# A change to a kernel

A Trainium2 kernel in Tile for eight cores. Each change is traced through the code before it is run; then its result is given, and at the end why.

## The inputs

From the reference program:

~~~python
kernel_name = 'mk_perceiver_d1_seqx_r2_18a80c'
~~~

The reference program's inputs, by name, type and shape, before any split over the cores:

~~~text
x: bfloat16 [4, 128, 512]
ctx_768: bfloat16 [4, 2048, 384]
L0_xattn_Wq: bfloat16 [512, 512]
L0_xattn_bq: bfloat16 [512]
L0_xattn_Wk: bfloat16 [384, 512]
L0_xattn_bk: bfloat16 [512]
L0_xattn_Wv: bfloat16 [384, 512]
L0_xattn_bv: bfloat16 [512]
L0_attn_W_dq: bfloat16 [512, 128]
L0_attn_W_uq: bfloat16 [128, 512]
L0_attn_q_ln_g: bfloat16 [128]
L0_attn_q_ln_b: bfloat16 [128]
L0_attn_W_dkv: bfloat16 [512, 128]
L0_attn_W_ukv: bfloat16 [128, 1024]
L0_attn_kv_ln_g: bfloat16 [128]
L0_attn_kv_ln_b: bfloat16 [128]
L0_attn_W_o: bfloat16 [512, 512]
L0_ffn_gate_w: bfloat16 [16, 512]
L0_ffn_bias_e: bfloat16 [16]
L0_ffn_up_w: bfloat16 [16, 256, 512]
L0_ffn_down_w: bfloat16 [16, 512, 256]
L0_ffn_shared_up: bfloat16 [1024, 512]
L0_ffn_shared_down: bfloat16 [512, 1024]
~~~

## The kernel

This version passes the check below.

~~~python
import concourse.bass as bass
from concourse import mybir
from concourse.replica_groups import get_hbm_peer
BF = mybir.dt.bfloat16
F32 = mybir.dt.float32
ALU = mybir.AluOpType
ACTF = mybir.ActivationFunctionType
AX = mybir.AxisListType
GROUPS = [list(range(8))]
EPS = 1e-5
NEG = -1.0e30
ALL = ("core_a", "core_b", "hbm")
PAIR = ("core_a", "core_b")
def input_shard_spec():
    return {
        "x": (PAIR, None, None),
        "ctx_768": (PAIR, "hbm", None),
        "L0_ffn_up_w": (ALL, None, None),
        "L0_ffn_down_w": (ALL, None, None),
        "L0_ffn_shared_up": (ALL, None),
        "L0_ffn_shared_down": (None, ALL),
    }
def kernel(tc, ins, outs):
    nc = tc.nc
    with (
        tc.sbuf_pool(name="wt", bufs=1) as wt,
        tc.sbuf_pool(name="wk", bufs=1) as wk,
        tc.psum_pool(name="ps", bufs=1) as ps,
    ):
        mlp = wt.tile([128, 3], F32, name="mlp")
        oTp = wt.tile([128, 3, 128], BF, name="oTp")
        every = [wt.tile([128, 8, 128], BF, name=f"every{h}") for h in range(2)]
        cwr = nc.dram_tensor("cwr", (2, 8, 64), BF, kind="Internal").ap()
        a2 = [wt.tile([128, 512], BF, name=f"a2{c}") for c in range(4)]
        fin = wt.tile([64, 8, 512], BF, name="fin")
        fin2 = wt.tile([16, 8, 512], BF, name="fin2")
        shared = [mlp[:], oTp[:], every[0][:], every[1][:], cwr[:, :, :], a2[0][:], a2[1][:], a2[2][:], a2[3][:], fin[:], fin2[:]]
        with (
            tc.collective(replica_groups=GROUPS, shared_outs=shared, sems=16) as cc,
            tc.manual_schedule(),
        ):
            _body(tc, nc, ins, outs[0], wt, wk, ps, cc, mlp, oTp, every, cwr, a2, fin, fin2)
def _body(tc, nc, ins, out, wt, wk, ps, cc, mlp, oTp, every, cwr, a2, fin, fin2):
    V, S, T, P, SP = nc.vector, nc.scalar, nc.tensor, nc.gpsimd, nc.sync
    def tp(shape, dt=BF):
        return ps.tile(shape, dt, name="tp", tag="tp", bufs=2)
    def pw(shape, dt=BF):
        return ps.tile(shape, dt, name="pw", tag="pw", bufs=2)
    def mm(shape, dt=F32):
        return ps.tile(shape, dt, name="mm", tag="mm", bufs=4)
    def sb(shape, dt, name):
        return wk.tile(shape, dt, name=name, tag=name, bufs=1)
    warm = wt.tile([128, 512], BF, name="warm")
    V.memset(warm[:], 0.0)
    def dummy(ap, n, w=512):
        for _ in range(n):
            T.matmul(ap, warm[:, 0:128], warm[:, 0:w], start=True, stop=True)
    mh = wt.tile([128, 2], F32, name="mh")
    V.memset(mh[:], -0.5)
    jnk = wt.tile([128, 2], F32, name="jnk")
    S.activation(jnk[:], mh[:], ACTF.Exp)
    dm = pw([128, 512], F32)
    dummy(dm[:], 7)
    ident = wt.tile([128, 128], BF, name="ident")
    P.memset(ident[:], 0.0)
    P.affine_select(out=ident[:], in_=ident[:], compare_op=ALU.not_equal, fill=1.0, base=0,
                    pattern=[[-1, 128]], channel_multiplier=1)
    onesr = wt.tile([1, 128], BF, name="onesr")
    P.memset(onesr[:], 1.0)
    ones1 = wt.tile([128, 128], BF, name="ones1")
    P.memset(ones1[:], 1.0)
    onesm = wt.tile([128, 128], BF, name="onesm")
    P.memset(onesm[:], 1.0 / 512.0)
    bqr = wt.tile([4, 128], BF, name="bqr")
    S.dma_start(out=bqr[:], in_=ins["L0_xattn_bq"][:].rearrange("(a p) -> a p", a=4))
    isel = wt.tile([128, 8, 64], BF, name="isel")
    pid = V.partition_id()
    half = pid % 2
    V.tensor_copy(isel[:, 0, :], ident[:, bass.ds(half * 64, 64)])
    S.copy(isel[:, 1, :], isel[:, 0, :])
    S.copy(isel[:, 2:4, :], isel[:, 0:2, :])
    S.copy(isel[:, 4:8, :], isel[:, 0:4, :])
    def load(name, shape, src, eng=SP):
        t = wt.tile(shape, BF, name=name)
        eng.dma_start(out=t[:], in_=src)
        return t
    cp = "(c p) h -> p c h"
    xb = load("xb", [128, 512], ins["x"][0])
    wkn = load("wkn", [128, 3, 512], ins["L0_xattn_Wk"][:, :].rearrange(cp, p=128))
    wq = load("wq", [128, 4, 512], ins["L0_xattn_Wq"][:, :].rearrange(cp, p=128))
    cv = ins["ctx_768"][0].rearrange("(j c p) d -> p j c d", p=128, c=2)
    ctxn = [load(f"ctxn{j}", [128, 2, 384], cv[:, j]) for j in range(4)]
    wv = load("wv", [128, 3, 512], ins["L0_xattn_Wv"][:, :].rearrange(cp, p=128))
    rows = wt.tile([1, 528], BF, name="rows")
    SP.dma_start(out=rows[:, 0:512], in_=ins["L0_xattn_bv"][:].rearrange("(a p) -> a p", a=1))
    wd = wt.tile([128, 4, 256], BF, name="wd")
    SP.dma_start(out=wd[:, :, 0:128], in_=ins["L0_attn_W_dq"][:, :].rearrange(cp, p=128))
    SP.dma_start(out=wd[:, :, 128:256], in_=ins["L0_attn_W_dkv"][:, :].rearrange(cp, p=128))
    vec = wt.tile([4, 128], BF, name="vec")
    for i, n in enumerate(["L0_attn_q_ln_g", "L0_attn_q_ln_b", "L0_attn_kv_ln_g", "L0_attn_kv_ln_b"]):
        SP.dma_start(out=vec[i : i + 1, :], in_=ins[n][:].rearrange("(a p) -> a p", a=1))
    won = load("won", [128, 4, 512], ins["L0_attn_W_o"][:, :].rearrange(cp, p=128))
    wun = wt.tile([128, 5, 512], BF, name="wun")
    SP.dma_start(out=wun[:, 4, :], in_=ins["L0_ffn_shared_up"][:, :])
    gw = load("gw", [16, 512], ins["L0_ffn_gate_w"][:, :])
    SP.dma_start(out=rows[:, 512:528], in_=ins["L0_ffn_bias_e"][:].rearrange("(a p) -> a p", a=1))
    SP.dma_start(out=wun[:, 0:4, :], in_=ins["L0_ffn_up_w"][:, :, :].rearrange("e (c p) d -> p (e c) d", p=128))
    mask4 = wt.tile([128, 4, 128], BF, name="mask4")
    P.memset(mask4[:], 0.0)
    P.affine_select(out=mask4[:], in_=mask4[:], compare_op=ALU.is_ge, fill=NEG, base=0,
                    pattern=[[0, 4], [-1, 128]], channel_multiplier=1)
    def ppow(out, in_):
        P.tensor_tensor(out, in_, mh[0 : out.shape[0], 0 : out.shape[-1]], ALU.pow)
    st = sb([128, 6], F32, "st")
    mv = sb([128, 2], F32, "mv")
    V.bn_stats(st[:], xb[:])
    V.bn_aggr(mv[:], st[:])
    ve = sb([128, 1], F32, "ve")
    V.tensor_scalar(ve[:], mv[:, 1:2], EPS, None, ALU.add)
    rstd = sb([128, 1], F32, "rstd")
    ppow(rstd[:], ve[:])
    oneh = wt.tile([4, 4, 128], BF, name="oneh")
    P.memset(oneh[:], 0.0)
    P.affine_select(out=oneh[:], in_=oneh[:], compare_op=ALU.not_equal, fill=1.0, base=0,
                    pattern=[[-1, 4], [0, 128]], channel_multiplier=1)
    qpad = wt.tile([128, 16, 64], BF, name="qpad")
    P.memset(qpad[:], 0.0)
    vaug = wt.tile([128, 16, 33], BF, name="vaug")
    P.memset(vaug[:, :, 32:33], 1.0)
    gs8 = wt.tile([64, 8], F32, name="gs8")
    P.memset(gs8[:], -1.0e30)
    xc = sb([128, 512], BF, "xc")
    V.tensor_scalar(xc[:], xb[:], mv[:, 0:1], None, ALU.subtract)
    drs = sb([128, 128], BF, "drs")
    V.tensor_scalar(drs[:], ident[:], rstd[:], None, ALU.mult)
    wkT = [wt.tile([128, 384], BF, name=f"wkT{hc}") for hc in range(4)]
    def prep_wk(hc, eng):
        t = mm([128, 3, 128], BF)
        for c in range(3):
            T.transpose(t[:, c, :], wkn[:, c, hc * 128 : (hc + 1) * 128], ident[:])
        eng(wkT[hc][:], t[:].rearrange("p a b -> p (a b)"))
    prep_wk(0, S.copy)
    prep_wk(1, S.copy)
    xnT = [sb([128, 2, 128], BF, f"xnT{h}") for h in range(2)]
    xt_l = []
    for h in range(2):
        t = tp([128, 2, 128], F32)
        for c in range(2):
            T.matmul(t[:, c, :], xc[:, (2 * h + c) * 128 : (2 * h + c + 1) * 128], drs[:], start=True, stop=True)
        xt_l.append(t)
    S.copy(xnT[0][:], xt_l[0][:])
    V.tensor_copy(xnT[1][:], xt_l[1][:])
    prep_wk(2, V.tensor_copy)
    prep_wk(3, S.copy)
    vt = mm([128, 4], BF)
    T.transpose(vt[:], bqr[:], ident[0:4, 0:4])
    bqT = wt.tile([128, 4], F32, name="bqT")
    S.copy(bqT[:], vt[:])
    q_ps = [pw([128, 2, 128], F32) for _ in range(2)]
    qT = [sb([128, 2, 128], BF, f"qT{h}") for h in range(2)]
    for hc in range(4):
        for ic in range(4):
            T.matmul(q_ps[hc // 2][:, hc % 2, :], wq[:, ic, hc * 128 : (hc + 1) * 128], xnT[ic // 2][:, ic % 2, :],
                     start=(ic == 0), stop=(ic == 3))
    for h in range(2):
        V.tensor_tensor(qT[h][:], q_ps[h][:], bqT[:, 2 * h : 2 * h + 2].unsqueeze(2).to_broadcast([128, 2, 128]), ALU.add)
    ctxT = [wt.tile([128, 2, 3, 128], BF, name=f"ctxT{j}") for j in range(4)]
    def prep_ctx(j, eng):
        t = (tp if j < 2 else pw)([128, 2, 3, 128])
        for k in range(2):
            for dc in range(3):
                T.transpose(t[:, k, dc, :], ctxn[j][:, k, dc * 128 : (dc + 1) * 128], ident[:])
        eng(ctxT[j][:], t[:])
    prep_ctx(0, S.copy)
    prep_ctx(1, V.tensor_copy)
    qk_ps = [mm([128, 128]), mm([128, 2, 128])]
    qkT = sb([128, 128], BF, "qkT")
    qkT2 = sb([128, 2, 128], BF, "qkT2")
    for c in (1, 2, 0):
        o = qk_ps[1][:, c - 1, :] if c else qk_ps[0][:]
        for hc in range(4):
            T.matmul(o, wkT[hc][:, c * 128 : (c + 1) * 128], qT[hc // 2][:, hc % 2, :], start=(hc == 0), stop=(hc == 3))
    V.tensor_scalar(qkT2[:], qk_ps[1][:], 512.0 ** -0.5, None, ALU.mult)
    S.mul(qkT[:], qk_ps[0][:], 512.0 ** -0.5)
    s_l = [mm([128, 4, 128]), mm([128, 4, 128])]
    def scores(j):
        for k in range(2):
            o = s_l[j // 2][:, 2 * (j % 2) + k, :]
            for dc in range(3):
                T.matmul(o, qkT2[:, dc - 1, :] if dc else qkT[:], ctxT[j][:, k, dc, :], start=(dc == 0), stop=(dc == 2))
    prep_ctx(2, S.copy)
    prep_ctx(3, V.tensor_copy)
    scores(0)
    scores(1)
    mx = sb([128, 2], F32, "mx")
    V.tensor_reduce(mx[:, 0:1], s_l[0][:].rearrange("p a b -> p (a b)"), AX.X, ALU.max)
    nm0 = sb([128, 1], F32, "nm0")
    V.tensor_scalar(nm0[:], mx[:, 0:1], -1.0, None, ALU.mult)
    scores(2)
    scores(3)
    V.tensor_reduce(mx[:, 1:2], s_l[1][:].rearrange("p a b -> p (a b)"), AX.X, ALU.max)
    ml = sb([128, 3], F32, "ml")
    V.tensor_scalar(ml[:, 0:1], mx[:, 1:2], -1.0, nm0[:], ALU.mult, ALU.min)
    b_ps = pw([128, 512], F32)
    T.matmul(b_ps[:], onesr[:], rows[:, 0:512], start=True, stop=True)
    cs = pw([128, 256], F32)
    for c in range(4):
        T.matmul(cs[:], onesm[:], wd[:, c, :], start=(c == 0), stop=(c == 3))
    xbv = sb([128, 512], F32, "xbv")
    l0 = sb([128, 1], F32, "l0")
    c0 = sb([128, 1], F32, "c0")
    pj = [sb([128, 4, 128], BF, f"pj{k}") for k in range(2)]
    pT = [sb([128, 4, 128], BF, f"pT{k}") for k in range(2)]
    S.activation(pj[0][:], s_l[0][:], ACTF.Exp, bias=nm0[:], accum_out=l0[:])
    S.activation(pj[1][:], s_l[1][:], ACTF.Exp, bias=ml[:, 0:1], accum_out=ml[:, 2:3])
    S.activation(c0[:], mx[:, 0:1], ACTF.Exp, bias=ml[:, 0:1])
    def turn_p(k):
        t = tp([128, 4, 128])
        for i in range(4):
            T.transpose(t[:, i, :], pj[k][:, i, :], ident[:])
        V.tensor_copy(pT[k][:], t[:])
    def weighted(o, k, dc):
        for i in range(4):
            T.matmul(o, ctxn[2 * k + i // 2][:, i % 2, dc * 128 : (dc + 1) * 128], pT[k][:, i, :], start=(i == 0), stop=(i == 3))
    o_0 = mm([128, 3, 128])
    turn_p(0)
    V.tensor_tensor(xbv[:], b_ps[:], xb[:], ALU.add)
    for dc in range(3):
        weighted(o_0[:, dc, :], 0, dc)
    V.tensor_tensor(ml[:, 1:2], l0[:], c0[:], ALU.mult)
    dc0 = sb([128, 128], BF, "dc0")
    V.tensor_scalar(dc0[:], ident[:], c0[:], None, ALU.mult)
    for arm in tc.SwitchCoreId([mybir.EngineType.Pool], n=128):
        pe = get_hbm_peer(arm.pa)
        cc.remote_dma(mlp[:], ml[:], remote_sem=cc.sems[0], pid=pe.peer_pid, routing_id=pe.peer_routing_id,
                      dma_engine_mask=pe.peer_dma_mask)
    cc.wait_inc(cc.sems[0], 16, acquire=[mlp[:]])
    csb = wt.tile([128, 256], BF, name="csb")
    S.copy(csb[:], cs[:])
    turn_p(1)
    c0_ps = pw([128, 128], F32)
    T.matmul(c0_ps[:], ones1[:], dc0[:], start=True, stop=True)
    c0b = sb([128, 128], F32, "c0b")
    S.copy(c0b[:], c0_ps[:])
    o_0s = sb([128, 3, 128], F32, "o_0s")
    V.tensor_tensor(o_0s[:], o_0[:], c0b[:].unsqueeze(1).to_broadcast([128, 3, 128]), ALU.mult)
    o_ps = [mm([128, 512]) for _ in range(3)]
    oT = sb([128, 3, 128], BF, "oT")
    for dc in range(3):
        weighted(o_ps[dc][:, 0:128], 1, dc)
        V.tensor_tensor(oT[:, dc, :], o_ps[dc][:, 0:128], o_0s[:, dc, :], ALU.add)
    lo = sb([128, 2], F32, "lo")
    V.tensor_tensor(lo[:, 0:1], ml[:, 1:2], ml[:, 2:3], ALU.add)
    nmn = sb([128, 1], F32, "nmn")
    ee = sb([128, 2], F32, "ee")
    V.tensor_tensor(nmn[:], ml[:, 0:1], mlp[:, 0:1], ALU.min)
    S.activation(ee[:, 0:1], ml[:, 0:1], ACTF.Exp, bias=nmn[:], scale=-1.0)
    S.activation(ee[:, 1:2], mlp[:, 0:1], ACTF.Exp, bias=nmn[:], scale=-1.0)
    V.tensor_tensor(lo[:, 1:2], mlp[:, 1:2], mlp[:, 2:3], ALU.add)
    wdc = wt.tile([128, 4, 256], BF, name="wdc")
    V.tensor_tensor(wdc[:], wd[:], csb[:].unsqueeze(1).to_broadcast([128, 4, 256]), ALU.subtract)
    lt = sb([128, 2], F32, "lt")
    V.tensor_tensor(lt[:], ee[:], lo[:], ALU.mult)
    V.tensor_tensor(lt[:, 0:1], lt[:, 0:1], lt[:, 1:2], ALU.add)
    V.reciprocal(lt[:, 0:1], lt[:, 0:1])
    V.tensor_scalar(ee[:], ee[:], lt[:, 0:1], None, ALU.mult)
    for arm in tc.SwitchCoreId([mybir.EngineType.Pool], n=128):
        pe = get_hbm_peer(arm.pa)
        cc.remote_dma(oTp[:], oT[:], remote_sem=cc.sems[1], pid=pe.peer_pid, routing_id=pe.peer_routing_id,
                      dma_engine_mask=pe.peer_dma_mask)
    cc.wait_inc(cc.sems[1], 16, acquire=[oTp[:]])
    wuq = wt.tile([128, 512], BF, name="wuq")
    wukv = wt.tile([128, 1024], BF, name="wukv")
    P.memset(wuq[0:1, 0:1], 0.0)
    P.memset(wukv[0:1, 0:1], 0.0)
    SP.dma_start(out=wuq[:], in_=ins["L0_attn_W_uq"][:, :])
    SP.dma_start(out=wukv[:], in_=ins["L0_attn_W_ukv"][:, :])
    wdn = wt.tile([128, 8, 256], BF, name="wdn")
    P.memset(wdn[0:1, 0, 0:1], 0.0)
    SP.dma_start(out=wdn[:], in_=ins["L0_ffn_down_w"][:, :, :].rearrange("e (c p) i -> p (e c) i", p=128))
    wsdn = wt.tile([128, 4, 128], BF, name="wsdn")
    P.memset(wsdn[0:1, 0, 0:1], 0.0)
    SP.dma_start(out=wsdn[:], in_=ins["L0_ffn_shared_down"][:, :].rearrange("(c p) i -> p c i", p=128))
    won2 = [wt.tile([128, 4, 2, 128], BF, name=f"won2{tt}") for tt in range(2)]
    def reorder(tt):
        for c in range(4):
            P.tensor_copy(won2[tt][:, c].rearrange("p u (s d) -> p u s d", s=4),
                          won[:, c, tt * 256 : tt * 256 + 256].rearrange("p (s u d) -> p u s d", s=4, u=2))
    reorder(0)
    reorder(1)
    vt = pw([128, 4])
    T.transpose(vt[:], vec[:], ident[0:4, 0:4])
    vecT = wt.tile([128, 4], F32, name="vecT")
    V.tensor_copy(vecT[:], vt[:])
    gwT = wt.tile([128, 4, 16], BF, name="gwT")
    def prep_gate():
        t = pw([128, 4, 16])
        for c in range(4):
            T.transpose(t[:, c, :], gw[:, c * 128 : (c + 1) * 128], ident[0:16, 0:16])
        S.mul(gwT[:], t[:], 0.5)
    biasb = wt.tile([64, 16], F32, name="biasb")
    def prep_bias():
        b_ps = tp([64, 16], F32)
        T.matmul(b_ps[:], onesr[:, 0:64], rows[:, 512:528], start=True, stop=True)
        V.tensor_scalar(biasb[:], b_ps[:], 0.5, None, ALU.add)
    upT = [wt.tile([128, 4, 128], BF, name=f"upT{i}") for i in range(5)]
    def prep_up(it, eng, bank=pw):
        t = bank([128, 4, 128])
        for c in range(4):
            T.transpose(t[:, c, :], wun[:, it, c * 128 : (c + 1) * 128], ident[:])
        eng(upT[it][:], t[:])
    prep_gate()
    prep_bias()
    x1 = sb([128, 512], BF, "x1")
    x1b = [x1[:, 256 * h : 256 * h + 256] for h in range(2)]
    for h in range(2):
        hs = slice(256 * h, 256 * h + 256)
        yo = mm([128, 256])
        for c in range(3):
            T.matmul(yo[:], oT[:, c, :], wv[:, c, hs], start=(c == 0), stop=(c == 2))
        V.scalar_tensor_tensor(xbv[:, hs], yo[:], ee[:, 0:1], xbv[:, hs], ALU.mult, ALU.add)
    prep_up(4, S.copy, tp)
    yp = [mm([128, 256]) for _ in range(2)]
    for h in range(2):
        hs = slice(256 * h, 256 * h + 256)
        for c in range(3):
            T.matmul(yp[h][:], oTp[:, c, :], wv[:, c, hs], start=(c == 0), stop=(c == 2))
        V.scalar_tensor_tensor(x1b[h], yp[h][:], ee[:, 1:2], xbv[:, hs], ALU.mult, ALU.add)
    woT = [[wt.tile([128, 512], BF, name=f"woT{a}{b}") for b in range(2)] for a in range(2)]
    woC = [[wt.tile([128, 512], BF, name=f"woC{a}{b}") for b in range(2)] for a in range(2)]
    wos = [wt.tile([128, 2], F32, name=f"wos{tt}") for tt in range(2)]
    def prep_wo(tt, u):
        t = pw([128, 4, 128])
        for c in range(4):
            T.transpose(t[:, c, :], won2[tt][:, c, u, :], ident[:])
        S.activation(woT[tt][u][:], t[:].rearrange("p a b -> p (a b)"), ACTF.Copy, accum_out=wos[tt][:, u : u + 1])
    def prep_wos(tt, eng):
        eng.tensor_scalar(wos[tt][:], wos[tt][:], 1.0 / 512.0, None, ALU.mult)
    def prep_woc(tt, u, eng):
        eng.tensor_scalar(woC[tt][u][:], woT[tt][u][:], wos[tt][:, u : u + 1], None, ALU.subtract)
    wosb = [wt.tile([128, 2], BF, name=f"wosb{b}") for b in range(2)]
    mvb = wt.tile([128, 1], BF, name="mvb")
    dnT = [wt.tile([128, 512], BF, name=f"dnT{i}") for i in range(5)]
    def prep_dn(it, eng, bank=pw):
        t = bank([128, 4, 128])
        for c in range(4):
            if it < 4:
                src = wdn[:, (it // 2) * 4 + c, (it % 2) * 128 : (it % 2 + 1) * 128]
            else:
                src = wsdn[:, c, :]
            T.transpose(t[:, c, :], src, ident[:])
        eng(dnT[it][:], t[:].rearrange("p a b -> p (a b)"))
    s_l2 = [mm([128, 4, 128]) for _ in range(2)]
    up0_ps = pw([128, 4, 128])
    for c in range(4):
        T.transpose(up0_ps[:, c, :], wun[:, 0, c * 128 : (c + 1) * 128], ident[:])
    x1T = [sb([128, 2, 128], BF, f"x1T{h}") for h in range(2)]
    stx = sb([128, 2, 6], F32, "stx")
    V.bn_stats(stx[:, 0, :], x1b[0])
    for h in range(2):
        t = tp([128, 2, 128])
        for c in range(2):
            T.transpose(t[:, c, :], x1[:, (2 * h + c) * 128 : (2 * h + c + 1) * 128], ident[:])
        (V.tensor_copy if h else S.copy)(x1T[h][:], t[:])
        if h == 0:
            up2_ps = pw([128, 4, 128])
            for c in range(4):
                T.transpose(up2_ps[:, c, :], wun[:, 2, c * 128 : (c + 1) * 128], ident[:])
    S.copy(upT[0][:], up0_ps[:])
    S.copy(upT[2][:], up2_ps[:])
    V.bn_stats(stx[:, 1, :], x1b[1])
    V.bn_aggr(mv[:], stx[:].rearrange("p a b -> p (a b)"))
    e1 = sb([128, 1], F32, "e1")
    z = tp([128, 256], F32)
    for c in range(4):
        T.matmul(z[:], x1T[c // 2][:, c % 2, :], wdc[:, c, :], start=(c == 0), stop=(c == 3))
    prep_wo(0, 0)
    prep_wo(0, 1)
    for b in range(2):
        T.matmul(s_l2[b][:], isel[:, 0:2, :], mask4[:], start=True, stop=False)
    prep_wo(1, 0)
    st2 = sb([128, 2, 6], F32, "st2")
    mv2 = sb([128, 2, 2], F32, "mv2")
    zn = sb([128, 2, 128], BF, "zn")
    V.bn_stats(st2[:, 0, :], z[:, 0:128])
    V.bn_stats(st2[:, 1, :], z[:, 128:256])
    V.bn_aggr(mv2[:, 0, :], st2[:, 0, :])
    V.tensor_scalar(e1[:], mv[:, 1:2], EPS, EPS, ALU.add, ALU.mult)
    V.bn_aggr(mv2[:, 1, :], st2[:, 1, :])
    va = sb([128, 2], F32, "va")
    V.tensor_scalar(va[:], mv2[:, :, 1], e1[:], None, ALU.add)
    co = sb([128, 2], F32, "co")
    ppow(co[:], va[:])
    x1c = sb([128, 512], BF, "x1c")
    for h in range(2):
        P.tensor_scalar(x1c[:, 256 * h : 256 * h + 256], x1b[h], mv[:, 0:1], None, ALU.subtract)
    for i in range(2):
        V.tensor_scalar(zn[:, i, :], z[:, i * 128 : (i + 1) * 128], mv2[:, i, 0:1], None, ALU.subtract)
    dq = sb([128, 64], BF, "dq")
    dk = sb([128, 128], BF, "dk")
    V.tensor_scalar(dq[:], isel[:, 0, :], co[:, 0:1], None, ALU.mult)
    V.tensor_scalar(dk[:], ident[:], co[:, 1:2], None, ALU.mult)
    tqw, tk = tp([128, 512], F32), tp([128, 128], F32)
    tq = tqw[:, 0:64]
    w11 = mm([128, 4, 128], BF)
    for c in range(4):
        T.transpose(w11[:, c, :], won2[1][:, c, 1, :], ident[:])
    up3_ps = mm([128, 4, 128], BF)
    for c in range(4):
        T.transpose(up3_ps[:, c, :], wun[:, 3, c * 128 : (c + 1) * 128], ident[:])
    T.matmul(tq, zn[:, 0, :], dq[:], start=True, stop=True)
    T.matmul(tk[:], zn[:, 1, :], dk[:], start=True, stop=True)
    ckT = sb([128, 128], BF, "ckT")
    cqT = sb([128, 64], BF, "cqT")
    V.tensor_scalar(cqT[:], tq, vecT[:, 0:1], vecT[:, 1:2], ALU.mult, ALU.add)
    V.tensor_copy(upT[3][:], up3_ps[:])
    S.activation(ckT[:], tk[:], ACTF.Identity, scale=vecT[:, 2:3], bias=vecT[:, 3:4])
    qh = [pw([128, 8, 64], F32), pw([128, 4, 64], F32)]
    dummy(qh[0][:].rearrange("p a b -> p (a b)"), 1)
    for a in range(2):
        for c in range(4):
            T.matmul(qh[a][:, c, :], wuq[:, c * 128 : (c + 1) * 128], cqT[:], start=True, stop=True)
    kp = [tp([128, 2, 128], F32), tp([128, 2, 128], F32)]
    for c in range(4):
        T.matmul(kp[c // 2][:, c % 2, :], wukv[:, c * 128 : (c + 1) * 128], ckT[:], start=True, stop=True)
    def st_mask(b):
        s_l2.append((tp if b else mm)([128, 4, 128], F32))
        T.matmul(s_l2[2 + b][:], mask4[:, 0, :], isel[:], start=True, stop=False)
    st_mask(0)
    kT = [sb([128, 2, 128], BF, f"kT{a}") for a in range(2)]
    def put_q(cpair, r, act=False):
        c0 = 2 * cpair
        dst = qpad[32 * r : 32 * r + 32, :, :].rearrange("p (c r) q -> p r c q", r=4)[:, r, c0 : c0 + 2]
        src = qh[r % 2][32 * r : 32 * r + 32, c0 : c0 + 2, :]
        if act:
            S.mul(dst, src, 32.0 ** -0.5)
        else:
            V.tensor_scalar(dst, src, 32.0 ** -0.5, None, ALU.mult)
    put_q(0, 1, True)
    for r in (0, 2, 3):
        put_q(0, r)
    S.copy(kT[0][:], kp[0][:])
    S.copy(kT[1][:], kp[1][:])
    put_q(1, 1, True)
    put_q(1, 3, True)
    put_q(1, 0)
    put_q(1, 2)
    S.activation(woT[1][1][:], w11[:].rearrange("p a b -> p (a b)"), ACTF.Copy, accum_out=wos[1][:, 1:2])
    prep_wos(0, P)
    P.tensor_copy(wosb[0][:], wos[0][:])
    P.tensor_copy(mvb[:], mv[:, 0:1])
    prep_woc(0, 0, P)
    prep_woc(0, 1, P)
    nmb = [sb([128, 4], BF, f"nmb{b}") for b in range(2)]
    pT2 = [sb([128, 4, 128], BF, f"pT2{b}") for b in range(2)]
    nmT = [sb([4, 128], BF, f"nmT{b}") for b in range(2)]
    for b in range(2):
        s_ps = s_l2[b]
        for k in range(4):
            s = 4 * b + k
            T.matmul(s_ps[:, k, :], qpad[:, 2 * s : 2 * s + 2, :], kT[b][:, k // 2, :], start=False, stop=(k == 3))
        V.tensor_reduce(nmb[b][:], s_ps[:], AX.X, ALU.max, negate=True)
        if b == 0:
            st_mask(1)
    def st_scores(b):
        for c in range(2):
            T.matmul(s_l2[2 + b][:, 2 * c : 2 * c + 2, :], kT[b][:, c, :], qpad[:, 4 * (2 * b + c) : 4 * (2 * b + c) + 4, :],
                     start=False, stop=False)
    def fold(b):
        for k in range(4):
            T.matmul(s_l2[2 + b][:, k, :], oneh[:, k, :], nmT[b][:], start=False, stop=(k == 3))
        S.activation(pT2[b][:], s_l2[2 + b][:], ACTF.Exp)
    v_ps = pw([128, 512], F32)
    T.matmul(v_ps[:], ckT[:], wukv[:, 512:1024], start=True, stop=True)
    st_scores(0)
    nt = tp([4, 128])
    T.transpose(nt[:], nmb[0][:], ident[:])
    S.copy(nmT[0][:], nt[:])
    S.copy(vaug[:, :, 0:32], v_ps[:].rearrange("p (h d) -> p h d", d=32))
    st_scores(1)
    nt = tp([4, 128])
    T.transpose(nt[:], nmb[1][:], ident[:])
    V.tensor_copy(nmT[1][:], nt[:])
    fold(0)
    xtw = [mm([128, 8, 64]), mm([128, 8, 64])]
    xt = [t[:, 0:2, :] for t in xtw]
    fold(1)
    prep_wos(1, V)
    P.tensor_copy(wosb[1][:], wos[1][:])
    prep_woc(1, 0, V)
    prep_woc(1, 1, V)
    prep_dn(4, V.tensor_copy)
    prep_dn(2, S.copy)
    av = [sb([128, 4, 32], BF, f"av{b}") for b in range(2)]
    avT = [sb([128, 2, 64], BF, f"avT{b}") for b in range(2)]
    def attend(b):
        a_ps = tp([128, 4, 33], F32)
        for k in range(4):
            for u in range(2):
                h0 = slice(64 * u, 64 * u + 64)
                T.matmul(a_ps[h0, k, :], pT2[b][:, k, h0], vaug[:, 2 * (4 * b + k) + u, :], start=True, stop=True)
        rl = sb([128, 4], F32, f"rl{b}")
        V.reciprocal(rl[:], a_ps[:, :, 32])
        return a_ps, rl
    def divide(b, a_ps, rl):
        V.tensor_tensor(av[b][:], a_ps[:, :, 0:32], rl[:].unsqueeze(2).to_broadcast([128, 4, 32]), ALU.mult)
    def turn(b):
        t = (mm if b else tp)([128, 128], BF)
        T.transpose(t[:], av[b][:].rearrange("p a b -> p (a b)"), ident[:])
        (S.copy if b else V.tensor_copy)(avT[b][:], t[:].rearrange("p (u q) -> p u q", u=2))
    def add_xt(b, h):
        for c in (2 * h, 2 * h + 1):
            for u in range(2):
                T.matmul(xt[h][:, c % 2, :], woC[b][u][:, 128 * c : 128 * c + 128], avT[b][:, u, :],
                         start=False, stop=(b == 1 and c % 2 == 1 and u == 1))
    at = [attend(0), attend(1)]
    divide(0, *at[0])
    divide(1, *at[1])
    prep_dn(0, S.copy)
    for h in range(2):
        T.matmul(xt[h], warm[:, 0:128], warm[:, 0:128], start=True, stop=False)
    for h in range(2):
        for c in range(2):
            T.matmul(xt[h][:, c, :], x1c[:, 256 * h + 128 * c : 256 * h + 128 * c + 128], isel[:, 0, :], start=False, stop=False)
    turn(0)
    turn(1)
    prep_up(1, V.tensor_copy)
    add_xt(0, 0)
    add_xt(0, 1)
    mine = [sb([128, 2, 64], BF, f"mine{h}") for h in range(2)]
    msq = [sb([128, 2, 64], BF, f"msq{h}") for h in range(2)]
    for h in range(2):
        add_xt(1, h)
        (V.tensor_copy if h else S.copy)(mine[h][:], xt[h])
        for c0, c1, sem in ((0, 2, 8),) if h else ((0, 1, 2), (1, 2, 14)):
            dst = every[h][:, :, 64 * c0 : 64 * c1]
            inc = cc.remote_dma_broadcast_einops(dst, mine[h][:, c0:c1, :].rearrange("p c q -> p (c q)"),
                                                 remote_sem=cc.sems[sem], repeat="R p f -> S p R f")
            cc.wait_inc(cc.sems[sem], inc, acquire=[dst])
    S.activation(msq[0][:], mine[0][:], ACTF.Square)
    V.tensor_tensor(msq[1][:], mine[1][:], mine[1][:], ALU.mult)
    prep_dn(1, S.copy)
    lg_ps = mm([64, 16])
    lg = lg_ps[:]
    for c in range(4):
        T.matmul(lg, mine[c // 2][:, c % 2, :], gwT[:, c, :], start=(c == 0), stop=(c == 3))
    mo = tp([64, 2], F32)
    var = mo[:, 1:2]
    T.matmul(mo[:, 0:1], isel[:, 0, :], mvb[:], start=True, stop=False)
    for b in range(2):
        for u in range(2):
            T.matmul(mo[:, 0:1], avT[b][:, u, :], wosb[b][:, u : u + 1], start=False, stop=(b == 1 and u == 1))
    for c in range(4):
        T.matmul(var, msq[c // 2][:, c % 2, :], onesm[:, 0:1], start=(c == 0), stop=(c == 3))
    ve3 = sb([64, 1], F32, "ve3")
    V.tensor_scalar(ve3[:], var, EPS, None, ALU.add)
    mb = sb([64, 1], F32, "mb")
    mean = sb([64, 1], F32, "mean")
    V.tensor_scalar(mb[:], mo[:, 0:1], ve3[:], None, ALU.mult)
    V.tensor_copy(mean[:], mo[:, 0:1])
    rr = sb([64, 1], F32, "rr")
    ppow(rr[:], ve3[:])
    sel = wt.tile([128, 112], BF, name="sel")
    P.memset(sel[:], 0.0)
    P.tensor_copy(sel[:, 48:64], ident[:, 0:16])
    for r in range(1, 8):
        P.tensor_tensor(sel[:, 48:64], sel[:, 48:64], ident[:, 16 * r : 16 * r + 16], ALU.add)
    prep_dn(3, V.tensor_copy)
    xs = mm([64, 4, 128], BF)
    for c in range(4):
        T.transpose(xs[:, c, :], mine[c // 2][:, c % 2, :], ident[:])
    sc0 = sb([64, 16], F32, "sc0")
    S.activation(sc0[:], lg, ACTF.Tanh, scale=rr[:])
    x2v = sb([64, 256], BF, "x2v")
    x2r = sb([64, 257], F32, "x2r")
    x2rc = sb([16, 257], F32, "x2rc")
    S.activation(x2v[:], xs[:, 2:4, :].rearrange("p a b -> p (a b)"), ACTF.Identity, scale=ve3[:], bias=mb[:])
    S.activation(x2r[:, 0:256], xs[:, 0:2, :].rearrange("p a b -> p (a b)"), ACTF.Identity, bias=mean[:])
    scb = sb([64, 4, 4], F32, "scb")
    V.scalar_tensor_tensor(scb[:].rearrange("p g k -> p (g k)"), sc0[:], 0.5, biasb[:], ALU.mult, ALU.add)
    scr = sb([64, 4, 4], F32, "scr")
    scrf = scr[:].rearrange("p g k -> p (g k)")
    pr = sb([64, 4, 6], F32, "pr")
    V.tensor_tensor(pr[:, :, 0:3], scb[:, :, 0:3], scb[:, :, 1:4], ALU.add)
    V.tensor_tensor(pr[:, :, 3:5], scb[:, :, 0:2], scb[:, :, 2:4], ALU.add)
    V.tensor_tensor(pr[:, :, 5:6], scb[:, :, 0:1], scb[:, :, 3:4], ALU.add)
    V.tensor_scalar(scrf, sc0[:], 0.5, 0.5, ALU.mult, ALU.add)
    V.reduce_max(gs8[:, 0:4], pr[:], axis=AX.X)
    g8 = sb([64, 8], F32, "g8")
    V.max(g8[:], gs8[:])
    msk = sb([64, 4, 4], F32, "msk")
    mskf = msk[:].rearrange("p g k -> p (g k)")
    V.scalar_tensor_tensor(msk[:], gs8[:, 0:4].unsqueeze(2).to_broadcast([64, 4, 4]), g8[:, 1:2], scb[:],
                           ALU.is_ge, ALU.mult)
    m8 = sb([64, 8], F32, "m8")
    V.max(m8[:], mskf)
    w16 = sb([64, 16], F32, "w16")
    ws = sb([64, 1], F32, "ws")
    V.scalar_tensor_tensor(w16[:], mskf, m8[:, 3:4], scrf, ALU.is_ge, ALU.mult, accum_out=ws[:])
    V.tensor_scalar(ws[:], ws[:], 1e-20, 1.0 / 2.5, ALU.add, ALU.mult)
    V.reciprocal(ws[:], ws[:])
    cwp = sb([64, 16], BF, "cwp")
    V.tensor_scalar(cwp[:], w16[:], ws[:], None, ALU.mult)
    V.tensor_tensor(x2r[:, 256:257], rr[:], rr[:], ALU.mult)
    cwT = sb([16, 64], BF, "cwT")
    hT = [sb([128, 512], BF, f"hT{i}") for i in range(5)]
    perm = "p (s t i) -> p s t i"
    def hview(it):
        return hT[it][:].rearrange("p (t s i) -> p s t i", t=4, s=8)
    hr = {}
    ups = {}
    def up_mm(it, cs_):
        for c in cs_:
            T.matmul(ups[it][:], upT[it][:, c, :], every[c // 2][:, :, (c % 2) * 64 : (c % 2) * 64 + 64],
                     start=(c == 0), stop=(c == 3))
    def act(it):
        h = sb([128, 512], BF, f"hr{it}")
        S.activation(h[:], ups[it][:], ACTF.Relu)
        if it == 4:
            V.tensor_tensor(hview(4), h[:].rearrange(perm, s=8, t=4), h[:].rearrange(perm, s=8, t=4), ALU.mult)
        else:
            (P if it == 3 else V).tensor_tensor(h[:], h[:], h[:], ALU.mult)
        hr[it] = h
    for it, bank in ((4, tp), (0, pw), (1, tp)):
        ups[it] = bank([128, 512], F32)
        up_mm(it, (0,))
    for it in (4, 0, 1):
        up_mm(it, (1,))
    up_mm(4, (2, 3))
    up_mm(0, (2, 3))
    up_mm(1, (2,))
    t = pw([16, 64])
    T.transpose(t[:], cwp[:], ident[0:64, 0:64])
    V.tensor_copy(cwT[:], t[:])
    up_mm(1, (3,))
    act(4)
    inc = cc.remote_dma_broadcast_einops(cwr[:, :, :], cwT[:], remote_sem=cc.sems[3], rearrange="R (S e) t -> S e R t")
    cc.wait_inc(cc.sems[3], inc, acquire=[cwr[:, :, :]])
    act(0)
    act(1)
    ups[2] = tp([128, 512], F32)
    up_mm(2, range(4))
    act(2)
    ups[3] = tp([128, 512], F32)
    up_mm(3, range(4))
    y = [[mm([128, 512])] for _ in range(3)]
    y.append([mm([128, 256]), None])
    cwb = [sb([128, 512], BF, f"cwb{e}") for e in range(2)]
    for e in range(2):
        SP.dma_start(out=cwb[e][:], in_=cwr[e].rearrange("r t -> (r t)").partition_broadcast(128))
    SP.dma_start(out=x2rc[:], in_=x2r[48:64, :])
    y[3][1] = pw([128, 256], F32)
    for tt in range(3):
        T.matmul(y[tt][0][:], hT[4][:, tt * 128 : (tt + 1) * 128], dnT[4][:], start=True, stop=False)
    for k in range(2):
        T.matmul(y[3][k][:], hT[4][:, 384:512], dnT[4][:, 256 * k : 256 * k + 256], start=True, stop=False)
    groups = [((0, 1), slice(0, 32), 0), ((2,), slice(0, 48), 32), ((3,), slice(48, 64), 0)]
    f_ps = [[tp([64, 256], F32) for _ in range(2)], [], []]
    def residual(g):
        sl = groups[g][1]
        T.matmul(f_ps[g][1][0 : sl.stop - sl.start, :], ident[0:64, sl], x2v[:], start=True, stop=False)
    def total(g):
        tts, sl, _ = groups[g]
        for tt in tts:
            w = sel[:, 48 - 16 * tt + sl.start : 48 - 16 * tt + sl.stop]
            for k in range(2):
                T.matmul(f_ps[g][k][0 : sl.stop - sl.start, :], w, a2[tt][:, 256 * k : 256 * k + 256],
                         start=(k == 0 and tt == tts[0]), stop=(tt == tts[-1]))
    residual(0)
    def weigh(it, g):
        tk_ = (slice(None), slice(None), slice(2 * g, 2 * g + 2))
        V.tensor_tensor(hview(it)[tk_], hr[it][:].rearrange(perm, s=8, t=4)[tk_], cwb[it // 2][:].rearrange(perm, s=8, t=4)[tk_],
                        ALU.mult)
    act(3)
    for it, g in ((0, 0), (1, 0), (2, 0), (0, 1), (1, 1), (3, 0), (2, 1), (3, 1)):
        weigh(it, g)
    part = [sb([128, 512], BF, f"part{tt}") for tt in range(4)]
    def send(tt, cols, sem, eng, src):
        eng(part[tt][:, cols], src)
        inc = cc.remote_dma_broadcast_einops(a2[tt][:, cols], part[tt][:, cols], remote_sem=cc.sems[sem],
                                             rearrange="R (S i) f -> S (R i) f")
        cc.wait_inc(cc.sems[sem], inc, acquire=[a2[tt][:, cols]])
    for tt, it in ((0, 0), (0, 1), (1, 0), (0, 2), (1, 1), (0, 3), (1, 2), (1, 3), (2, 0), (2, 1), (2, 2), (2, 3)):
        T.matmul(y[tt][0][:], hT[it][:, tt * 128 : (tt + 1) * 128], dnT[it][:], start=False, stop=(it == 3))
        if it == 3:
            send(tt, slice(0, 512), 9 + tt, V.tensor_copy if tt == 1 else S.copy, y[tt][0][:])
    for k in range(2):
        for it in range(4):
            T.matmul(y[3][k][:], hT[it][:, 384:512], dnT[it][:, 256 * k : 256 * k + 256], start=False, stop=(it == 3))
        send(3, slice(256 * k, 256 * k + 256), (12, 15)[k], S.copy if k else V.tensor_copy, y[3][k][:])
    ov = out.rearrange("b (h q) f -> q (b h) f", h=2)
    late = []
    def finish(g):
        tts, sl, r0 = groups[g]
        rows_g = slice(r0, r0 + 16 * len(tts))
        xg = x2rc if g == 2 else x2r
        r2g = xg[rows_g, 256:257]
        fo = sb([64, 512], BF, f"fo{g}")
        V.scalar_tensor_tensor(fo[rows_g, 0:256], f_ps[g][0][rows_g, :], r2g, xg[rows_g, 0:256],
                               ALU.mult, ALU.add)
        S.mul(fo[rows_g, 256:512], f_ps[g][1][rows_g, :], r2g)
        pieces = [(slice(r0 + 16 * i, r0 + 16 * i + 16), 16 * tt, slice(0, 512)) for i, tt in enumerate(tts)]
        if g == 2:
            pieces = [(rows_g, 48, slice(256 * k, 256 * k + 256)) for k in range(2)]
        for i, (rs, q0, cols) in enumerate(pieces):
            dst = (fin2[:, :, cols] if g == 2 else fin[rs])
            sem = cc.sems[((4, 6), (7,), (13, 5))[g][i]]
            inc = cc.remote_dma_broadcast_einops(dst, fo[rs, cols], remote_sem=sem, repeat="R p f -> S p R f")
            cc.wait_inc(sem, inc, acquire=[dst])
            if not (g == 2 and i):
                late.append((ov[q0 : q0 + 16], fin2[:] if g == 2 else dst))
    total(0)
    finish(0)
    f_ps[1] = [mm([64, 256], F32), mm([64, 256], F32)]
    f_ps[2] = [mm([64, 256], F32), pw([64, 256], F32)]
    residual(1)
    total(1)
    finish(1)
    residual(2)
    total(2)
    finish(2)
    for i in (0, 1, 3, 2):
        (S if i == 3 else SP).dma_start(out=late[i][0], in_=late[i][1])
~~~

## The check

Each version is built for the chip and then run in the instruction-level simulator with its race detector on. The run must end, and the outputs must be finite and agree with the reference within bounds. A version can fail by a data race, a semaphore race, a deadlock, NaN or inf, wrong values, a read of memory that it has not written, or a refusal by the build. The simulator fills memory that was never written with NaN and refuses most reads of bytes that still belong to an earlier tile. Tile gives a tile its slot at its first write; tiles of one tag take their slots in the order in which the code first writes them, while other ready work may be reordered; a deadlock over slots is found when the kernel is built. The race detector takes semaphore waits and drains, with what follows from them, as order. Queue order serves between TensorE's matmuls and transposes, except in the row-tile case below; on another engine it does not order a compute instruction's write after an earlier compute instruction's read, whatever the distance. It also counts as data races, when nothing orders them, two engines on one PSUM bank and 32-partition quadrant, reads included; two matmuls from different row tiles of one tiling mode into one bank and quadrant; and two Pool instructions in which different Q7 cores both read or both write the same 16 partitions, the cores being counted from each operand's start partition. A wait on an engine's compute instruction covers its earlier compute instructions. Most reads of SBUF or PSUM bytes last written under another tensor's name are refused, padding included.

## Change 1, to the kernel above

~~~diff
--- before.py
+++ after.py
@@ -214,19 +214,17 @@
     S.activation(pj[0][:], s_l[0][:], ACTF.Exp, bias=nm0[:], accum_out=l0[:])
     S.activation(pj[1][:], s_l[1][:], ACTF.Exp, bias=ml[:, 0:1], accum_out=ml[:, 2:3])
     S.activation(c0[:], mx[:, 0:1], ACTF.Exp, bias=ml[:, 0:1])
-    def turn_p(k):
+    def turn_p(k, eng):
         t = tp([128, 4, 128])
         for i in range(4):
             T.transpose(t[:, i, :], pj[k][:, i, :], ident[:])
-        V.tensor_copy(pT[k][:], t[:])
+        eng(pT[k][:], t[:])
     def weighted(o, k, dc):
         for i in range(4):
             T.matmul(o, ctxn[2 * k + i // 2][:, i % 2, dc * 128 : (dc + 1) * 128], pT[k][:, i, :], start=(i == 0), stop=(i == 3))
     o_0 = mm([128, 3, 128])
-    turn_p(0)
+    turn_p(0, V.tensor_copy)
     V.tensor_tensor(xbv[:], b_ps[:], xb[:], ALU.add)
-    for dc in range(3):
-        weighted(o_0[:, dc, :], 0, dc)
     V.tensor_tensor(ml[:, 1:2], l0[:], c0[:], ALU.mult)
     dc0 = sb([128, 128], BF, "dc0")
     V.tensor_scalar(dc0[:], ident[:], c0[:], None, ALU.mult)
@@ -237,28 +235,31 @@
     cc.wait_inc(cc.sems[0], 16, acquire=[mlp[:]])
     csb = wt.tile([128, 256], BF, name="csb")
     S.copy(csb[:], cs[:])
-    turn_p(1)
+    turn_p(1, S.copy)
+    for dc in range(3):
+        weighted(o_0[:, dc, :], 0, dc)
     c0_ps = pw([128, 128], F32)
     T.matmul(c0_ps[:], ones1[:], dc0[:], start=True, stop=True)
     c0b = sb([128, 128], F32, "c0b")
     S.copy(c0b[:], c0_ps[:])
+    wdc = wt.tile([128, 4, 256], BF, name="wdc")
+    V.tensor_tensor(wdc[:], wd[:], csb[:].unsqueeze(1).to_broadcast([128, 4, 256]), ALU.subtract)
     o_0s = sb([128, 3, 128], F32, "o_0s")
     V.tensor_tensor(o_0s[:], o_0[:], c0b[:].unsqueeze(1).to_broadcast([128, 3, 128]), ALU.mult)
+    nmn = sb([128, 1], F32, "nmn")
+    ee = sb([128, 2], F32, "ee")
     o_ps = [mm([128, 512]) for _ in range(3)]
     oT = sb([128, 3, 128], BF, "oT")
     for dc in range(3):
         weighted(o_ps[dc][:, 0:128], 1, dc)
         V.tensor_tensor(oT[:, dc, :], o_ps[dc][:, 0:128], o_0s[:, dc, :], ALU.add)
+        if dc == 0:
+            V.tensor_tensor(nmn[:], ml[:, 0:1], mlp[:, 0:1], ALU.min)
+            S.activation(ee[:, 0:1], ml[:, 0:1], ACTF.Exp, bias=nmn[:], scale=-1.0)
+            S.activation(ee[:, 1:2], mlp[:, 0:1], ACTF.Exp, bias=nmn[:], scale=-1.0)
     lo = sb([128, 2], F32, "lo")
     V.tensor_tensor(lo[:, 0:1], ml[:, 1:2], ml[:, 2:3], ALU.add)
-    nmn = sb([128, 1], F32, "nmn")
-    ee = sb([128, 2], F32, "ee")
-    V.tensor_tensor(nmn[:], ml[:, 0:1], mlp[:, 0:1], ALU.min)
-    S.activation(ee[:, 0:1], ml[:, 0:1], ACTF.Exp, bias=nmn[:], scale=-1.0)
-    S.activation(ee[:, 1:2], mlp[:, 0:1], ACTF.Exp, bias=nmn[:], scale=-1.0)
     V.tensor_tensor(lo[:, 1:2], mlp[:, 1:2], mlp[:, 2:3], ALU.add)
-    wdc = wt.tile([128, 4, 256], BF, name="wdc")
-    V.tensor_tensor(wdc[:], wd[:], csb[:].unsqueeze(1).to_broadcast([128, 4, 256]), ALU.subtract)
     lt = sb([128, 2], F32, "lt")
     V.tensor_tensor(lt[:], ee[:], lo[:], ALU.mult)
     V.tensor_tensor(lt[:, 0:1], lt[:, 0:1], lt[:, 1:2], ALU.add)
~~~

### Trace

1. The hunks, in order.
 - `turn_p` gains a parameter `eng`. The copy out of its `tp` tile becomes `eng(pT[k][:], t[:])`.
 - `turn_p(0, V.tensor_copy)` keeps its engine. The twelve `weighted(o_0[:, dc, :], 0, dc)` matmuls leave the place before the `ml` product and the first `SwitchCoreId`.
 - `turn_p(1, S.copy)` moves the drain of the second `tp` tile to the Scalar engine. The `o_0` matmuls now stand after it, still before `c0_ps`.
 - `wdc` and its subtraction move up, after `S.copy(c0b[:], c0_ps[:])` and before `o_0s`.
 - `nmn` and `ee` are declared earlier. Their three instructions now run inside the `oT` loop at `dc == 0`.
 - No semaphore index, shape, tag or `bufs` count changes.

2. The callers of `turn_p`: a missing second argument would stop the build. The calls printed are `turn_p(0, V.tensor_copy)` and `turn_p(1, S.copy)`. The later `turn(b)` is another function. Both calls carry the argument.

3. Is `S.copy(pT[1][:], t[:])` legal? The source is bf16 in PSUM, 4*128*2 = 1024 bytes per partition, and the destination is bf16 in SBUF. The Trainium skill's PSUM page lets ScalarE read PSUM at any dtype aligned to its element size. The narrow-write limit concerns PSUM outputs, and this output is SBUF. `[128, 4, 128]` matches on both sides. The operand is allowed.

4. The `tp` slots. Before this point `prep_ctx(0)` and `prep_ctx(1)` use them, drained by S and V. `turn_p(0)` takes one slot after the `ctxT[0]` copy, `turn_p(1)` the other after the `ctxT[1]` copy. The next `tp` tile is `b_ps` of `prep_bias`, which needs the `turn_p(0)` tile released by V's copy of `pT[0]`. After that comes `prep_up(4, S.copy, tp)`, which needs the `turn_p(1)` tile released, now by S. That S copy waits only on four transposes, and they wait on `pj[1]`, an Exp earlier on S. No loop appears.

5. The `mm` slots, by first write. The sequence is wk0, wk1, wk2, wk3 in slots 0 to 3, `vt` 0, `qk_ps[1]` 1, `qk_ps[0]` 2, `s_l[0]` 3, `s_l[1]` 0, `o_0` 1, `o_ps[0]` 2, `o_ps[1]` 3, `o_ps[2]` 0. Does moving the `o_0` matmuls alter it? Between the old and new places PE writes only the `turn_p(1)` transposes, in `tp`. `o_0` is still written before `o_ps[0]`, so the sequence stands. `o_0` needs `qk_ps[1]` drained by `V.tensor_scalar(qkT2...)`. `o_ps[1]` needs `s_l[0]` read by V's maximum and S's first Exp, and `o_ps[2]` needs `s_l[1]` read likewise. All those reads are earlier in their queues than anything waiting on the new matmuls.

6. The `pw` slots. `b_ps` and `cs` are live, and `c0_ps` takes the slot of `b_ps` once V has done `xbv = b_ps + xb`. That V line still precedes. The next `pw` tile, `vt`, needs `cs` read by `S.copy(csb[:], cs[:])`, which is first in S's new run. This closes too.

7. PE order by hand: transposes of `pj[1]`; then `o_0` dc = 0, 1, 2 with four matmuls each over `pT[0]`; then `c0_ps`; then `o_ps[0..2]` over `pT[1]`. For `o_0` the three groups share one bank, 1536 bytes. Each group's `start=True` clears the bank's written-bits, but dc = 0 has finished its i = 3 before dc = 1 starts, and the PSUM page says the clear touches bits, not data. The columns are disjoint. All three sums survive.

8. Could PE and another engine meet in a bank? S reads the `turn_p(1)` bank while PE writes `o_0`, a different tag and bank. V reads `o_0` for `o_0s` while PE may write `o_ps[0]`, slot 2 against slot 1. V reads `o_ps[0]` while PE writes `o_ps[1]`, slot 3. S reads `c0_ps` in a `pw` bank. Eight banks hold 2+2+4 tiles, one each.

9. Now the cross-engine cycle question. V's order is: `pT[0]` copy, `xbv`, `ml[:, 1:2]`, `dc0`, `wdc`, `o_0s`, `oT[0]`, `nmn`, `oT[1]`, `oT[2]`, `lo`. S's order is: three Exps, `csb`, `pT[1]`, `c0b`, `ee[:, 0:1]`, `ee[:, 1:2]`.
 - `wdc` waits on `csb`; S reaches that after the Exps and PE's `cs` matmuls.
 - `o_0s` waits on `c0b`, thus on PE's `c0_ps`, thus on `dc0`, which V issued earlier.
 - `oT[0]` waits on `o_ps[0]`, thus on `pT[1]`, which S does before `c0b`.
 - `nmn` waits on `mlp`; both S instructions wait on `nmn`, and nothing V does through `oT[2]` waits on them.
 Every arrow points back to an earlier place, so S and V do not block each other.

10. The remote part. V now stops for `mlp` between `oT[0]` and `oT[1]`, so the `oT` send on `cc.sems[1]` depends on the peer's `ml`. Could both cores wait for each other? The peer's `ml` send needs `ml[:, 0:1]` and `ml[:, 1:2]` from V and `ml[:, 2:3]` from S's second Exp. All are written before the first switch, and none depends on received data. Pool issues that send before it reaches the `oT` send. Each core therefore sends `ml` unconditionally, and the exchange finishes.

11. Are the reads of `mlp` covered? `cc.wait_inc(cc.sems[0], 16, acquire=[mlp[:]])` still stands above the loop, and the first reader remains V's `nmn`, followed by the S Exp and V's `lo[:, 1:2]`. The increment and threshold are untouched. `ml` is not written after its send, so the outgoing read races with nothing.

12. Who writes the bytes of each moved read? `wdc` reads `wd`, loaded by two SP transfers covering columns 0:128 and 128:256, and `csb`, written whole by S just above. `ee[:, 0:1]` reads `ml[:, 0:1]` and `nmn`, the latter written on the line above. `lt = ee * lo` comes after both Exps and both `lo` halves. `o_0s` reads all of `o_0`, written in step 7, and `c0b`. `oT` slices are written for dc = 0, 1, 2 before the send. No name is used before its declaration.

13. Values. The formulas are the same: `nmn = min(ml0, mlp0)`, the scale stays -1.0, and `wdc = wd - csb`. ScalarE's copy of the bf16 transposes goes from bf16 to bf16, so nothing is lost. `S.copy` takes no table data that Exp would spoil; the ScalarE page lists copy as filler in every set.

14. Space is unaffected, since the same tiles under the same tags are declared in another order.

15. Weighing: nothing found leads to a failure. The riskiest new access is V's read of `mlp` placed ahead of the `oT` send. It is closed by `cc.remote_dma(mlp[:], ml[:], ...)`, which depends on no received data, together with the acquire above the loop. The forecast is that the version passes.

Verdict before the run: it passes the check (chance of passing: 91 in 100).

### Result

The version passed the check.

## Why change 1 passed

A near version read memory that it had not written, or went out of bounds:

~~~text
concourse.bass_interp.WorkerFailure: Worker process crashed during simulation: 3 (exit code 1), 4 (exit code 1), 8 (exit code 1)
Worker 3 raised RuntimeError: Attempt to read data for sbuf tensor ee_548 (id: 80) accessed memory that's uninitialized
(The other workers' errors are in this exception's `raised`, and on stderr.)
~~~

From that version to this one:

~~~diff
--- before.py
+++ after.py
@@ -254,6 +254,5 @@
         weighted(o_ps[dc][:, 0:128], 1, dc)
         V.tensor_tensor(oT[:, dc, :], o_ps[dc][:, 0:128], o_0s[:, dc, :], ALU.add)
-        if dc:
-            continue
+        if dc == 0:
             V.tensor_tensor(nmn[:], ml[:, 0:1], mlp[:, 0:1], ALU.min)
             S.activation(ee[:, 0:1], ml[:, 0:1], ACTF.Exp, bias=nmn[:], scale=-1.0)
~~~

The place most easily broken is the moved softmax correction inside the `oT` loop. `ee` is allocated before the loop, and only the two `S.activation` lines write its columns before `V.tensor_tensor(lt[:], ee[:], lo[:], ALU.mult)` reads both. The line `if dc == 0:` makes those writers run exactly once: at `dc` 0 they are issued, at 1 and 2 they are skipped.

The near version had `if dc:` and `continue` there, with the three instructions indented after `continue`. At `dc` 0 the whole block is skipped; at 1 and 2 `continue` leaves first. The minimum and both Exps are never emitted. `nmn` is then unwritten too, but its only readers vanish with it, so the first read to fail is of `ee`, likely the `lt` product. That is the message: `ee_548` "accessed memory that's uninitialized". The deciding rule, from the check's statement and the message, is that a read of never-written bytes by a Vector instruction is refused.

The move to `dc == 0` also puts a wait for `mlp` ahead of the `oT` send. `cc.wait_inc` holds no engine itself; it makes later accesses to the acquired `mlp` wait for the count. Since the `ml` send uses only local results and precedes the `oT` send on Pool, the exchange cannot cycle.

The trace in hindsight. The forecast was right. Step 12 decided it: it names the writers of both `ee` columns ahead of `lt`, which is what the near version lacks, and steps 9 and 10 close the engine order and the exchange between the peers. The slot counts in steps 4 to 6 recount correctly: `o_0` in slot 1, then `o_ps` in 2, 3 and 0; `c0_ps` follows `b_ps`, and `vt` follows `cs`. The pass settles the doubts over the `mlp` wait and the moved matmuls in the simulator; on a chip, not run.

To carry over. When writers are moved into a loop under a guard on the index, run the guard for every trip and confirm that each column read after the loop is written on at least one of them; code indented after `continue` emits nothing.
